# First version of the two-layer graph kernel (adjacency mix with LayerNorm, then affinity attention with LayerNorm): five hand-synchronised engine programs, 16 groups of two graphs, split float32r products

A Trainium2 kernel in raw Bass, reviewed for correctness before it was run.

## The reference

~~~python
import numpy as np
import jax
import jax.numpy as jnp
def _softmax(x, axis=-1):
    return jax.nn.softmax(x, axis=axis)
def _gelu(x):
    return jax.nn.gelu(x, approximate=True)
def _silu(x):
    return jax.nn.silu(x)
def _sigmoid(x):
    return jax.nn.sigmoid(x)
def _layernorm(x, axis=-1, eps=1e-05):
    m = jnp.mean(x, axis=axis, keepdims=True)
    v = jnp.var(x, axis=axis, keepdims=True)
    return (x - m) / jnp.sqrt(v + eps)
def _scatter_add(tgt, idx, src, axis=0):
    return tgt.at[idx].add(src)
def _segment_sum(src, seg, n):
    return jax.ops.segment_sum(src, seg, n)
kernel_name = 'mk_adj_resnorm_d2_adj_r2_773fdf'
def setup_inputs(seed: int=0):
    np.random.seed(seed)
    _w = jnp.asarray
    def _rec_inputs():
        import jax
        import jax.numpy as jnp
        _gk = jax.random.key(seed)
        x = -9.229e-05 + 0.9999 * jax.random.normal(jax.random.fold_in(_gk, 1), (32, 256, 512), jnp.float32)
        _a = jax.random.bernoulli(jax.random.fold_in(_gk, 2), 0.0078125, (256, 256))
        _a = jnp.logical_or(_a, jnp.swapaxes(_a, -1, -2))
        _a = jnp.logical_or(_a, jnp.eye(256, dtype=bool))
        _af = _a.astype(jnp.float32)
        adj = _af
        return (x, adj)
    x, adj = _rec_inputs()
    def _L0_gnn_setup():
        import jax, jax.numpy as jnp
        import numpy as np
        DIM = 199
        K_HOP = 3
        def _khop_support(n, k):
            A = np.eye(n, dtype=np.float64)
            idx = np.arange(n)
            A[idx, (idx + 1) % n] = 1.0
            A[(idx + 1) % n, idx] = 1.0
            S = np.linalg.matrix_power(A, k)
            return (S > 0).astype(np.float32)
        key = jax.random.key(seed)
        kx, kk = jax.random.split(key)
        batch, n, f = (128, DIM, 512)
        x = jax.random.normal(kx, (batch, n, f), dtype=jnp.float32)
        support = jnp.asarray(_khop_support(n, K_HOP))
        limit = float(np.sqrt(6.0 / (n + n)))
        kernel = jax.random.uniform(kk, (n, n), minval=-limit, maxval=limit, dtype=jnp.float32)
        bias = jnp.zeros((f,), dtype=jnp.float32)
        return {'x': x, 'support': support, 'kernel': kernel, 'bias': bias}
    _L0_gnn_all = _L0_gnn_setup()
    _L0_gnn_in = {k: v for k, v in _L0_gnn_all.items() if k in ('bias',)}
    del _L0_gnn_all
    def _L1_gnn_setup():
        import jax, jax.numpy as jnp
        import numpy as np
        EPS = 1e-08
        def _row_stochastic_causal(A, causal_mask):
            A = A * causal_mask
            deg = jnp.maximum(A.sum(axis=-1, keepdims=True), EPS)
            return A / deg
        key = jax.random.key(seed)
        k = jax.random.split(key, 5)
        B, N, D = (4, 1024, 512)
        s = 1.0 / np.sqrt(D)
        h = jax.random.normal(k[0], (B, N, D), dtype=jnp.float32)
        W_lang = jax.random.normal(k[1], (D, D), dtype=jnp.float32) * s
        W_grav = jax.random.normal(k[2], (D, D), dtype=jnp.float32) * s
        W_V = jax.random.normal(k[3], (D, D), dtype=jnp.float32) * s
        W_O = jax.random.normal(k[4], (D, D), dtype=jnp.float32) * s
        causal_mask = jnp.tril(jnp.ones((N, N), dtype=jnp.float32))
        gate_logit = jnp.zeros((), jnp.float32)
        log_sigma = jnp.zeros((), jnp.float32)
        return {'h': h, 'causal_mask': causal_mask, 'W_lang': W_lang, 'W_grav': W_grav, 'W_V': W_V, 'W_O': W_O, 'gate_logit': gate_logit, 'log_sigma': log_sigma}
    _L1_gnn_all = _L1_gnn_setup()
    _L1_gnn_in = {k: v for k, v in _L1_gnn_all.items() if k in ('W_lang', 'W_grav', 'W_V', 'W_O', 'gate_logit', 'log_sigma')}
    del _L1_gnn_all
    return {'x': x, 'adj': adj, 'L0_gnn_bias': _L0_gnn_in['bias'], 'L1_gnn_W_lang': _L1_gnn_in['W_lang'], 'L1_gnn_W_grav': _L1_gnn_in['W_grav'], 'L1_gnn_W_V': _L1_gnn_in['W_V'], 'L1_gnn_W_O': _L1_gnn_in['W_O'], 'L1_gnn_gate_logit': _L1_gnn_in['gate_logit'], 'L1_gnn_log_sigma': _L1_gnn_in['log_sigma']}
def reference(x, adj, L0_gnn_bias, L1_gnn_W_lang, L1_gnn_W_grav, L1_gnn_W_V, L1_gnn_W_O, L1_gnn_gate_logit, L1_gnn_log_sigma):
    import jax
    import jax.numpy as jnp
    def _L0_gnn_ref(x, support, kernel, bias):
        import jax, jax.numpy as jnp
        import numpy as np
        DIM = 199
        K_HOP = 3
        def _khop_support(n, k):
            A = np.eye(n, dtype=np.float64)
            idx = np.arange(n)
            A[idx, (idx + 1) % n] = 1.0
            A[(idx + 1) % n, idx] = 1.0
            S = np.linalg.matrix_power(A, k)
            return (S > 0).astype(np.float32)
        W = support * kernel
        out = jnp.einsum('bnf,nm->bmf', x, W)
        out = out + bias
        return out
    def _L1_gnn_ref(h, causal_mask, W_lang, W_grav, W_V, W_O, gate_logit, log_sigma):
        import jax, jax.numpy as jnp
        import numpy as np
        EPS = 1e-08
        def _row_stochastic_causal(A, causal_mask):
            A = A * causal_mask
            deg = jnp.maximum(A.sum(axis=-1, keepdims=True), EPS)
            return A / deg
        z_l = jnp.einsum('bnd,ed->bne', h, W_lang)
        z_g = jnp.einsum('bnd,ed->bne', h, W_grav)
        v = jnp.einsum('bnd,ed->bne', h, W_V)
        N = h.shape[-2]
        not_eye = 1.0 - jnp.eye(N, dtype=h.dtype)
        zn = z_l / jnp.maximum(jnp.linalg.norm(z_l, axis=-1, keepdims=True), EPS)
        A_l = jnp.maximum(jnp.einsum('bnd,bmd->bnm', zn, zn), 0.0) * not_eye
        sq = jnp.sum(z_g * z_g, axis=-1, keepdims=True)
        d2 = jnp.maximum(sq + jnp.swapaxes(sq, -1, -2) - 2.0 * jnp.einsum('bnd,bmd->bnm', z_g, z_g), 0.0)
        sigma = jnp.exp(log_sigma)
        A_g = jnp.exp(-d2 / (2.0 * sigma * sigma)) * not_eye
        K_l = _row_stochastic_causal(A_l, causal_mask)
        K_g = _row_stochastic_causal(A_g, causal_mask)
        w_l = jax.nn.sigmoid(gate_logit)
        K = w_l * K_l + (1.0 - w_l) * K_g
        out = jnp.einsum('bnm,bmd->bnd', K, v)
        return jnp.einsum('bnd,ed->bne', out, W_O)
    x = _layernorm(x + _L0_gnn_ref(x, adj, adj, L0_gnn_bias), axis=-1)
    x = _layernorm(x + _L1_gnn_ref(x, adj, L1_gnn_W_lang, L1_gnn_W_grav, L1_gnn_W_V, L1_gnn_W_O, L1_gnn_gate_logit, L1_gnn_log_sigma), axis=-1)
    return x
_drawn_inputs = setup_inputs
def setup_inputs(seed=0):
    import zlib
    import numpy as np
    out = dict(_drawn_inputs(seed))
    spreads = {'L0_gnn_bias': (0.0, 0.1)}
    factors = {}
    for name, (base, spread) in spreads.items():
        noise = np.random.default_rng([zlib.crc32(name.encode()), seed]).standard_normal(out[name].shape)
        drawn = base * np.exp(spread * noise) if base else spread * noise
        out[name] = jnp.asarray(drawn.astype(out[name].dtype))
    for name, factor in factors.items():
        out[name] = (out[name] * factor).astype(out[name].dtype)
    return out
~~~

## The kernel

A first version; none has passed the check yet.

The kernel runs both residual and LayerNorm layers over 32 graphs, two graphs per trip. Each engine has its own program, and the stages of neighbouring trips overlap through counting semaphores. Matmul operands are split into a float32r high part and a float32r remainder, and three products stand in for one fp32 product. The residual and `adj*adj` are folded into `mix_w`, and W_V and W_O into one matrix `wvo_s`. Norms come from Gram diagonals, and all eight PSUM banks are reused in a fixed rotation.

~~~python
from contextlib import ExitStack
import concourse.bass as bass
from concourse import mybir
F32 = mybir.dt.float32
F32R = mybir.dt.float32r
ALU = mybir.AluOpType
ACT = mybir.ActivationFunctionType
AX_X = mybir.AxisListType.X
P = 128
LN_EPS = 1e-5
EPS = 1e-8
PRODUCTS = ((0, 0), (0, 1), (1, 0))
def kernel_body(nc, x, adj, bias, w_lang_t, w_grav_t, w_v, w_o_t, gate, log_sigma, out):
    B, N, D = x.shape
    PAIR = 2
    J = N // P
    T = PAIR * J
    C = D // P
    TOK = PAIR * N
    G = B // PAIR
    assert N == 2 * P and D == 512 and TOK == 512 and T == 4 and C == 4 and G >= 4
    x_pairs = x.rearrange("b n f -> (b n) f").rearrange("(g t p) f -> g p t f", t=T, p=P)
    out_pairs = out.rearrange("b n f -> (b n) f").rearrange("(g t p) f -> g p t f", t=T, p=P)
    with ExitStack() as ctx:
        def sb(name, shape, dt=F32):
            return ctx.enter_context(nc.sbuf_tensor(name, shape, dt))
        def sem(name):
            return ctx.enter_context(nc.semaphore(name))
        def split(name, shape):
            return [sb(name + "_hi", shape, F32R), sb(name + "_lo", shape, F32R)]
        x_raw = sb("x_raw", [P, T, D])
        x_s = split("x", [P, T, D])
        mixed = sb("mixed", [P, T, D])
        h_new = sb("h_new", [P, T, D])
        h_res = sb("h_res", [P, T, D])
        h_t = split("h_t", [P, C, TOK])
        zl_t = split("zl_t", [P, C, TOK])
        zg_t = split("zg_t", [P, C, TOK])
        v_s = split("v", [P, T, D])
        y = sb("y", [P, T, D])
        wl_s = split("wl", [P, C, D])
        wg_s = split("wg", [P, C, D])
        wvo_s = split("wvo", [P, C, D])
        mix_s = split("mix", [P, J, N])
        mix_w = sb("mix_w", [P, J, N])
        mask = sb("mask", [P, J, N])
        bias_b = sb("bias_b", [P, D])
        ident = sb("ident", [P, J, P])
        aff = sb("aff", [P, 2, T, N])
        a_l, a_g = aff[:, 0], aff[:, 1]
        k_nm = sb("k_nm", [P, T, N])
        k_t = split("k_t", [P, T, N])
        row_r = sb("row_r", [P, T * P])
        row_sq = sb("row_sq", [P, T * P])
        diag = sb("diag", [P, J, P])
        norm2 = sb("norm2", [P, 2, T])
        guarded = sb("guarded", [P, T])
        r_l = sb("r_l", [P, T])
        deg = sb("deg", [P, 2, T])
        deg_max = sb("deg_max", [P, 2, T])
        deg_inv = sb("deg_inv", [P, 2, T])
        coef = sb("coef", [P, 2, T])
        branch_w = sb("branch_w", [P, 2, T])
        stats1 = sb("stats1", [P, T, 6])
        mv1 = sb("mv1", [P, T, 2])
        rstd1 = sb("rstd1", [P, 4, T])
        stats2 = sb("stats2", [P, T, 6])
        mv2 = sb("mv2", [P, T, 2])
        rstd2 = sb("rstd2", [P, 4, T])
        minus_half = sb("minus_half", [P, T])
        scal = sb("scal", [P, 8])
        d2_scale = scal[:, 7:8]
        bank = [ctx.enter_context(nc.psum_tensor(f"bank{i}", [P, 512], F32)) for i in range(8)]
        wl_raw, wg_raw, wv_raw = mixed[:], h_res[:], y[:]
        wo_raw = aff[:].rearrange("p a t n -> p (a t n)").rearrange("p (c e) -> p c e", c=C)
        ZL, ZG, GRAM_L, KT, GRAM_G = (0, 1, 2, 3), (4, 5, 6, 7), (0, 1), (2, 3), (4, 5)
        AGG, VAL, ROWS, HT, MIX = (6, 7, 2, 3), (6, 7, 2, 3), (0, 1), (4, 5, 6, 7), (0, 1, 2, 3)
        consts_loaded = sem("consts_loaded")
        wl_loaded = sem("wl_loaded")
        wg_loaded = sem("wg_loaded")
        vo_loaded = sem("vo_loaded")
        ident_made = sem("ident_made")
        gates_exp = sem("gates_exp")
        gates_step = sem("gates_step")
        mix_made = sem("mix_made")
        weights_hi = sem("weights_hi")
        weights_split = sem("weights_split")
        wvo_ready = sem("wvo_ready")
        wvo_hi = sem("wvo_hi")
        wvo_split = sem("wvo_split")
        mask_made = sem("mask_made")
        x_loaded = sem("x_loaded")
        x_hi_made = sem("x_hi_made")
        x_split = sem("x_split")
        mix_ready = sem("mix_ready")
        mix_out = sem("mix_out")
        stats1_made = sem("stats1_made")
        mean1_made = sem("mean1_made")
        rstd1_step = sem("rstd1_step")
        h_ready = sem("h_ready")
        h_saved = sem("h_saved")
        ht_ready = sem("ht_ready")
        ht_hi = sem("ht_hi")
        ht_split = sem("ht_split")
        zl_ready = sem("zl_ready")
        zl_hi = sem("zl_hi")
        zl_split = sem("zl_split")
        zg_ready = sem("zg_ready")
        zg_hi = sem("zg_hi")
        zg_split = sem("zg_split")
        gram_l_ready = sem("gram_l_ready")
        gram_g_ready = sem("gram_g_ready")
        diag_cut = sem("diag_cut")
        diag_l = sem("diag_l")
        diag_g = sem("diag_g")
        r_guarded = sem("r_guarded")
        r_made = sem("r_made")
        al_out = sem("al_out")
        ag_out = sem("ag_out")
        rows_ready = sem("rows_ready")
        rows_out = sem("rows_out")
        al_masked = sem("al_masked")
        d2_made = sem("d2_made")
        exp_made = sem("exp_made")
        al_made = sem("al_made")
        ag_made = sem("ag_made")
        coef_step = sem("coef_step")
        al_scaled = sem("al_scaled")
        k_made = sem("k_made")
        kt_ready = sem("kt_ready")
        kt_hi = sem("kt_hi")
        kt_split = sem("kt_split")
        v_ready = sem("v_ready")
        v_hi = sem("v_hi")
        v_split = sem("v_split")
        agg_ready = sem("agg_ready")
        y_sum = sem("y_sum")
        stats2_made = sem("stats2_made")
        mean2_made = sem("mean2_made")
        rstd2_step = sem("rstd2_step")
        y_ready = sem("y_ready")
        stored = sem("stored")
        def later(i):
            return not (isinstance(i, int) and i <= 0)
        block = ctx.enter_context(nc.Block())
        @block.sync
        def _(sp):
            def load_x(k):
                if later(k):
                    sp.wait_ge(x_split, k)
                sp.dma_start(x_raw[:], x_pairs[bass.ds(k, 1)].rearrange("g p t f -> p (g t) f")).then_inc(x_loaded, 16)
            def store(k):
                sp.wait_ge(y_ready, k * T + T)
                sp.dma_start(out_pairs[bass.ds(k, 1)].rearrange("g p t f -> p (g t) f"), y[:]).then_inc(stored, 16)
            load_x(0)
            sp.dma_start(mask[:], adj.rearrange("(j p) m -> p j m", p=P)).then_inc(consts_loaded, 16)
            sp.dma_start(bias_b[:], bias.broadcast_to([P, D])).then_inc(consts_loaded, 16)
            sp.dma_start(scal[:, 0:1], gate.broadcast_to([P, 1])).then_inc(consts_loaded, 16)
            sp.dma_start(scal[:, 1:2], log_sigma.broadcast_to([P, 1])).then_inc(consts_loaded, 16)
            sp.dma_start(wl_raw, w_lang_t.rearrange("(c p) e -> p c e", p=P)).then_inc(wl_loaded, 16)
            sp.dma_start(wg_raw, w_grav_t.rearrange("(c p) e -> p c e", p=P)).then_inc(wg_loaded, 16)
            sp.dma_start(wv_raw, w_v.rearrange("(c p) e -> p c e", p=P)).then_inc(vo_loaded, 16)
            sp.dma_start(wo_raw, w_o_t.rearrange("(c p) e -> p c e", p=P)).then_inc(vo_loaded, 16)
            load_x(1)
            load_x(2)
            load_x(3)
            with sp.Fori(1, G - 3) as i:
                store(i - 1)
                load_x(i + 3)
            for k in range(G - 4, G):
                store(k)
            sp.wait_ge(stored, 16 * G)
        @block.gpsimd
        def _(pool):
            def split_x(k):
                pool.wait_ge(x_loaded, k * 16 + 16)
                if later(k):
                    pool.wait_ge(mix_ready, k * T)
                nc.gpsimd.tensor_copy(x_s[0][:], x_raw[:]).then_inc(x_hi_made, 1)
                pool.wait_ge(x_hi_made, k + 1)
                nc.gpsimd.tensor_tensor(x_s[1][:], x_raw[:], x_s[0][:].bitcast(F32), ALU.subtract).then_inc(x_split, 1)
            def norm_factors(k, mv, f, mean_made, step):
                pool.wait_ge(mean_made, k * T + T)
                nc.gpsimd.tensor_scalar(f[:, 0, :], mv[:, :, 1], LN_EPS, None, ALU.add).then_inc(step, 1)
                nc.gpsimd.tensor_scalar(f[:, 1, :], mv[:, :, 0], -1.0, None, ALU.mult).then_inc(step, 1)
                pool.wait_ge(step, k * 4 + 1)
                nc.gpsimd.tensor_tensor(f[:, 2, :], f[:, 0, :], minus_half[:], ALU.pow).then_inc(step, 1)
                pool.wait_ge(step, k * 4 + 3)
                nc.gpsimd.tensor_tensor(f[:, 3, :], f[:, 1, :], f[:, 2, :], ALU.mult).then_inc(step, 1)
            def lang_norms(i):
                pool.wait_ge(diag_l, i * PAIR + PAIR)
                nc.gpsimd.tensor_scalar(guarded[:], norm2[:, 0, :], EPS * EPS, None, ALU.max).then_inc(r_guarded, 1)
                pool.wait_ge(r_guarded, i + 1)
                if later(i):
                    pool.wait_ge(rows_ready, i * 2)
                nc.gpsimd.tensor_tensor(r_l[:], guarded[:], minus_half[:], ALU.pow).then_inc(r_made, 1)
            def save_h(i):
                if later(i):
                    pool.wait_ge(y_sum, i * T)
                else:
                    pool.wait_ge(weights_split, 2)
                nc.gpsimd.tensor_copy(h_res[:], h_new[:]).then_inc(h_saved, 1)
            def affinity_parts(i):
                for b in range(PAIR):
                    pool.wait_ge(al_out, i * T + J * b + J)
                    if not later(i) and b == 0:
                        pool.wait_ge(mask_made, 1)
                    nc.gpsimd.tensor_tensor(a_l[:, J * b:J * b + J], a_l[:, J * b:J * b + J], mask[:],
                                            ALU.mult).then_inc(al_masked, 1)
                pool.wait_ge(rows_out, i * 2 + 2)
                for b in range(PAIR):
                    pool.wait_ge(ag_out, i * T + J * b + J)
                    for j in range(J):
                        t = J * b + j
                        last = nc.gpsimd.tensor_tensor(a_g[:, t], a_g[:, t], row_sq[:, N * b:N * b + N], ALU.add)
                    last.then_inc(d2_made, 1)
            def body(i, mix_ahead, norm_ahead):
                if norm_ahead:
                    norm_factors(i + 1, mv1, rstd1, mean1_made, rstd1_step)
                if mix_ahead:
                    split_x(i + 2)
                lang_norms(i)
                save_h(i)
                if later(i):
                    norm_factors(i - 1, mv2, rstd2, mean2_made, rstd2_step)
                affinity_parts(i)
            nc.gpsimd.memset(minus_half[:], -0.5)
            nc.gpsimd.memset(branch_w[:], 1.0)
            nc.gpsimd.memset(ident[:], 0.0).then_inc(ident_made, 1)
            pool.wait_ge(ident_made, 1)
            nc.gpsimd.affine_select(out=ident[:], in_=ident[:], compare_op=ALU.not_equal, fill=1.0, base=0,
                                    pattern=[[0, J], [-1, P]], channel_multiplier=1).then_inc(ident_made, 1)
            split_x(0)
            pool.wait_ge(mix_made, 1)
            nc.gpsimd.affine_select(out=mask[:], in_=mask[:], compare_op=ALU.not_equal, fill=0.0, base=0,
                                    pattern=[[P, J], [-1, N]], channel_multiplier=1).then_inc(mask_made, 1)
            norm_factors(0, mv1, rstd1, mean1_made, rstd1_step)
            split_x(1)
            body(0, True, True)
            with pool.Fori(1, G - 2) as i:
                body(i, True, True)
            body(G - 2, False, True)
            body(G - 1, False, False)
            norm_factors(G - 1, mv2, rstd2, mean2_made, rstd2_step)
        @block.scalar
        def _(act):
            def hi(dst, src):
                return nc.scalar.activation(dst, src, ACT.Identity)
            def norm1(k):
                act.wait_ge(rstd1_step, k * 4 + 4)
                if later(k):
                    act.wait_ge(h_saved, k)
                    act.wait_ge(ht_ready, k * C)
                for t in range(T):
                    nc.scalar.activation(h_new[:, t], mixed[:, t], ACT.Identity, bias=rstd1[:, 3, t:t + 1],
                                         scale=rstd1[:, 2, t:t + 1]).then_inc(h_ready, 1)
            def norm2_out(k):
                act.wait_ge(rstd2_step, k * 4 + 4)
                for t in range(T):
                    nc.scalar.activation(y[:, t], y[:, t], ACT.Identity, bias=rstd2[:, 3, t:t + 1],
                                         scale=rstd2[:, 2, t:t + 1]).then_inc(y_ready, 1)
            def ht_his(k):
                if later(k):
                    act.wait_ge(v_ready, k * T)
                for c in range(C):
                    act.wait_ge(ht_ready, k * C + c + 1)
                    hi(h_t[0][:, c], bank[HT[c]][:]).then_inc(ht_hi, 1)
            def val_his(i, ts):
                if later(i):
                    act.wait_ge(agg_ready, i * T)
                for t in ts:
                    act.wait_ge(v_ready, i * T + t + 1)
                    hi(v_s[0][:, t], bank[VAL[t]][:]).then_inc(v_hi, 1)
            def exps(i):
                for b in range(PAIR):
                    act.wait_ge(d2_made, i * PAIR + b + 1)
                    nc.scalar.activation(a_g[:, J * b:J * b + J], a_g[:, J * b:J * b + J], ACT.Exp,
                                         scale=d2_scale).then_inc(exp_made, 1)
            def scale_lang(i):
                act.wait_ge(coef_step, i * 3 + 3)
                for t in range(T):
                    nc.scalar.activation(a_l[:, t], a_l[:, t], ACT.Identity,
                                         scale=coef[:, 0, t:t + 1]).then_inc(al_scaled, 1)
            def kt_his(i):
                if later(i - 1):
                    act.wait_ge(agg_ready, i * T)
                for b in range(PAIR):
                    act.wait_ge(kt_ready, i * PAIR + b + 1)
                    hi(k_t[0][:, J * b:J * b + J], bank[KT[b]][:]).then_inc(kt_hi, 1)
            def body(i, norm_ahead):
                prev = later(i)
                if prev:
                    act.wait_ge(gram_l_ready, i * PAIR)
                for e in range(C):
                    act.wait_ge(zl_ready, i * C + e + 1)
                    hi(zl_t[0][:, e], bank[ZL[e]][:]).then_inc(zl_hi, 1)
                    if prev and e == 0:
                        exps(i - 1)
                if prev:
                    act.wait_ge(gram_g_ready, i * PAIR)
                for e in range(C):
                    act.wait_ge(zg_ready, i * C + e + 1)
                    hi(zg_t[0][:, e], bank[ZG[e]][:]).then_inc(zg_hi, 1)
                    if prev and e == 1:
                        scale_lang(i - 1)
                if prev:
                    kt_his(i - 1)
                act.wait_ge(r_made, i + 1)
                if prev:
                    act.wait_ge(k_made, i * T)
                for t in range(T):
                    nc.scalar.activation(a_l[:, t], bank[GRAM_L[t // J]][:, N * (t % J):N * (t % J) + N], ACT.Relu,
                                         scale=r_l[:, t:t + 1]).then_inc(al_out, 1)
                for t in range(T):
                    act.wait_ge(diag_g, i * PAIR + t // J + 1)
                    nc.scalar.activation(a_g[:, t], bank[GRAM_G[t // J]][:, N * (t % J):N * (t % J) + N],
                                         ACT.Identity, bias=norm2[:, 1, t:t + 1], scale=-2.0).then_inc(ag_out, 1)
                val_his(i, (0, 1))
                if norm_ahead:
                    norm1(i + 1)
                if prev:
                    act.wait_ge(al_made, i * T)
                for n, row in enumerate((row_r, row_sq)):
                    act.wait_ge(rows_ready, i * 2 + n + 1)
                    nc.scalar.copy(row[:], bank[ROWS[n]][:]).then_inc(rows_out, 1)
                val_his(i, (2, 3))
                if norm_ahead:
                    ht_his(i + 1)
                if prev:
                    norm2_out(i - 1)
            act.wait_ge(consts_loaded, 64)
            nc.scalar.activation(scal[:, 2:3], scal[:, 0:1], ACT.Exp, scale=-1.0).then_inc(gates_exp, 1)
            nc.scalar.activation(scal[:, 3:4], scal[:, 1:2], ACT.Exp).then_inc(gates_exp, 1)
            act.wait_ge(wl_loaded, 16)
            hi(wl_s[0][:], wl_raw).then_inc(weights_hi, 1)
            act.wait_ge(wg_loaded, 16)
            hi(wg_s[0][:], wg_raw).then_inc(weights_hi, 1)
            norm1(0)
            for c in range(C):
                act.wait_ge(wvo_ready, c + 1)
                hi(wvo_s[0][:, c], bank[HT[c]][:]).then_inc(wvo_hi, 1)
            ht_his(0)
            body(0, True)
            with act.Fori(1, G - 1) as i:
                body(i, True)
            body(G - 1, False)
            exps(G - 1)
            scale_lang(G - 1)
            kt_his(G - 1)
            norm2_out(G - 1)
        @block.vector
        def _(dve):
            def lo(dst, src, hi_part):
                return nc.vector.tensor_tensor(dst, src, hi_part.bitcast(F32), ALU.subtract)
            def layer_stats(k, t, src, stats, mv, summed, stats_made, mean_made):
                dve.wait_ge(summed, k * T + t + 1)
                nc.vector.bn_stats(stats[:, t, :], src[:, t]).then_inc(stats_made, 1)
                dve.wait_ge(stats_made, k * T + t + 1)
                nc.vector.bn_aggr(mv[:, t, :], stats[:, t, :]).then_inc(mean_made, 1)
            def mix_outs(k):
                for t in range(T):
                    dve.wait_ge(mix_ready, k * T + t + 1)
                    if later(k):
                        dve.wait_ge(h_ready, (k - 1) * T + t + 1)
                    nc.vector.tensor_tensor(mixed[:, t], bank[MIX[t]][:], bias_b[:], ALU.add).then_inc(mix_out, 1)
                    layer_stats(k, t, mixed, stats1, mv1, mix_out, stats1_made, mean1_made)
            def ht_los(k):
                for c in range(C):
                    dve.wait_ge(ht_hi, k * C + c + 1)
                    lo(h_t[1][:, c], bank[HT[c]][:], h_t[0][:, c]).then_inc(ht_split, 1)
            def lang_affinity(i):
                dve.wait_ge(rows_out, i * 2 + 1)
                for t in range(T):
                    dve.wait_ge(al_masked, i * PAIR + t // J + 1)
                    nc.vector.scalar_tensor_tensor(a_l[:, t], a_l[:, t], 1.0, row_r[:, N * (t // J):N * (t // J) + N],
                                                   ALU.mult, ALU.mult, accum_out=deg[:, 0, t:t + 1]).then_inc(al_made, 1)
            def grav_affinity(i):
                for t in range(T):
                    dve.wait_ge(exp_made, i * PAIR + t // J + 1)
                    nc.vector.scalar_tensor_tensor(a_g[:, t], a_g[:, t], 1.0, mask[:, t % J],
                                                   ALU.min, ALU.mult, accum_out=deg[:, 1, t:t + 1]).then_inc(ag_made, 1)
            def degrees(i):
                dve.wait_ge(al_made, i * T + T)
                dve.wait_ge(ag_made, i * T + T)
                nc.vector.tensor_scalar(deg_max[:], deg[:], EPS, None, ALU.max).then_inc(coef_step, 1)
                dve.wait_ge(coef_step, i * 3 + 1)
                nc.vector.reciprocal(deg_inv[:], deg_max[:]).then_inc(coef_step, 1)
                dve.wait_ge(coef_step, i * 3 + 2)
                nc.vector.tensor_tensor(coef[:], deg_inv[:], branch_w[:], ALU.mult).then_inc(coef_step, 1)
            def build_k(i):
                if later(i - 1):
                    dve.wait_ge(kt_ready, i * PAIR)
                dve.wait_ge(coef_step, i * 3 + 3)
                for t in range(T):
                    dve.wait_ge(al_scaled, i * T + t + 1)
                    nc.vector.scalar_tensor_tensor(k_nm[:, t], a_g[:, t], coef[:, 1, t:t + 1], a_l[:, t],
                                                   ALU.mult, ALU.add).then_inc(k_made, 1)
            def diagonals(i, which, banks, ready, done):
                for b in range(PAIR):
                    dve.wait_ge(ready, i * PAIR + b + 1)
                    blocks = bank[banks[b]][:].rearrange("p (a c) -> p a c", c=P)[:, 0:4:3, :]
                    nc.vector.tensor_tensor(diag[:], blocks, ident[:], ALU.mult).then_inc(diag_cut, 1)
                    dve.wait_ge(diag_cut, i * 2 * PAIR + which * PAIR + b + 1)
                    nc.vector.reduce_sum(norm2[:, which, J * b:J * b + J], diag[:], axis=AX_X).then_inc(done, 1)
            def kt_los(i):
                for b in range(PAIR):
                    dve.wait_ge(kt_hi, i * PAIR + b + 1)
                    lo(k_t[1][:, J * b:J * b + J], bank[KT[b]][:].rearrange("p (j n) -> p j n", j=J),
                       k_t[0][:, J * b:J * b + J]).then_inc(kt_split, 1)
            def residuals(i):
                dve.wait_ge(h_saved, i + 1)
                if later(i):
                    dve.wait_ge(stored, i * 16)
                for t in range(T):
                    dve.wait_ge(agg_ready, i * T + t + 1)
                    nc.vector.tensor_tensor(y[:, t], bank[AGG[t]][:], h_res[:, t], ALU.add).then_inc(y_sum, 1)
                    layer_stats(i, t, y, stats2, mv2, y_sum, stats2_made, mean2_made)
            def body(i, mix_ahead, norm_ahead):
                prev = later(i)
                for e in range(C):
                    dve.wait_ge(zl_hi, i * C + e + 1)
                    lo(zl_t[1][:, e], bank[ZL[e]][:], zl_t[0][:, e]).then_inc(zl_split, 1)
                    if prev and e == 0:
                        lang_affinity(i - 1)
                    if prev and e == 1:
                        grav_affinity(i - 1)
                        degrees(i - 1)
                for e in range(C):
                    dve.wait_ge(zg_hi, i * C + e + 1)
                    lo(zg_t[1][:, e], bank[ZG[e]][:], zg_t[0][:, e]).then_inc(zg_split, 1)
                    if prev and e == 1:
                        build_k(i - 1)
                if prev:
                    dve.wait_ge(r_guarded, i)
                diagonals(i, 0, GRAM_L, gram_l_ready, diag_l)
                if prev:
                    kt_los(i - 1)
                    dve.wait_ge(ag_out, i * T)
                    dve.wait_ge(rows_ready, i * 2)
                diagonals(i, 1, GRAM_G, gram_g_ready, diag_g)
                if prev:
                    residuals(i - 1)
                for t in range(T):
                    dve.wait_ge(v_hi, i * T + t + 1)
                    lo(v_s[1][:, t], bank[VAL[t]][:], v_s[0][:, t]).then_inc(v_split, 1)
                if norm_ahead:
                    ht_los(i + 1)
                if mix_ahead:
                    mix_outs(i + 2)
            dve.wait_ge(consts_loaded, 64)
            nc.vector.tensor_tensor(mix_w[:], mask[:], mask[:], ALU.mult).then_inc(mix_made, 1)
            dve.wait_ge(mix_made, 1)
            dve.wait_ge(ident_made, 2)
            mix_diag = mix_w[:].rearrange("p j (a c) -> p (j a) c", c=P)[:, 0:4:3, :]
            nc.vector.tensor_tensor(mix_diag, mix_diag, ident[:], ALU.add).then_inc(mix_made, 1)
            dve.wait_ge(mix_made, 2)
            nc.vector.tensor_copy(mix_s[0][:], mix_w[:]).then_inc(mix_made, 1)
            dve.wait_ge(mix_made, 3)
            lo(mix_s[1][:], mix_w[:], mix_s[0][:]).then_inc(mix_made, 1)
            dve.wait_ge(gates_exp, 2)
            nc.vector.tensor_scalar(scal[:, 4:5], scal[:, 2:3], 1.0, None, ALU.add).then_inc(gates_step, 1)
            nc.vector.tensor_tensor(scal[:, 5:6], scal[:, 3:4], scal[:, 3:4], ALU.mult).then_inc(gates_step, 1)
            dve.wait_ge(gates_step, 2)
            nc.vector.reciprocal(scal[:, 2:3], scal[:, 4:5]).then_inc(gates_step, 1)
            nc.vector.reciprocal(scal[:, 6:7], scal[:, 5:6]).then_inc(gates_step, 1)
            dve.wait_ge(gates_step, 4)
            nc.vector.tensor_scalar(branch_w[:, 0], branch_w[:, 0], scal[:, 2:3], None, ALU.mult).then_inc(gates_step, 1)
            nc.vector.tensor_scalar(d2_scale, scal[:, 6:7], -0.5, None, ALU.mult).then_inc(gates_step, 1)
            dve.wait_ge(gates_step, 5)
            nc.vector.tensor_scalar(branch_w[:, 1], branch_w[:, 0], -1.0, 1.0, ALU.mult, ALU.add).then_inc(gates_step, 1)
            dve.wait_ge(gates_step, 7)
            dve.wait_ge(weights_hi, 1)
            lo(wl_s[1][:], wl_raw, wl_s[0][:]).then_inc(weights_split, 1)
            dve.wait_ge(weights_split, 1)
            mix_outs(0)
            dve.wait_ge(weights_hi, 2)
            lo(wg_s[1][:], wg_raw, wg_s[0][:]).then_inc(weights_split, 1)
            for c in range(C):
                dve.wait_ge(wvo_hi, c + 1)
                lo(wvo_s[1][:, c], bank[HT[c]][:], wvo_s[0][:, c]).then_inc(wvo_split, 1)
            ht_los(0)
            mix_outs(1)
            body(0, True, True)
            with dve.Fori(1, G - 2) as i:
                body(i, True, True)
            body(G - 2, False, True)
            body(G - 1, False, False)
            lang_affinity(G - 1)
            grav_affinity(G - 1)
            degrees(G - 1)
            build_k(G - 1)
            kt_los(G - 1)
            residuals(G - 1)
        @block.tensor
        def _(pe):
            def product(dst, steps):
                n = 0
                for lhs, rhs in steps:
                    for a, b in PRODUCTS:
                        last = nc.tensor.matmul(dst, lhs(a), rhs(b), start=(n == 0), stop=(n == 3 * len(steps) - 1))
                        n += 1
                return last
            def mix(t):
                b, m = t // J, t % J
                steps = [(lambda s, j=j: mix_s[s][:, j, P * m:P * m + P], lambda s, j=j: x_s[s][:, J * b + j, :])
                         for j in range(J)]
                product(bank[MIX[t]][:], steps).then_inc(mix_ready, 1)
            def transpose_h(c):
                for t in range(T):
                    last = nc.tensor.transpose(bank[HT[c]][:, P * t:P * t + P], h_new[:, t, P * c:P * c + P],
                                               ident[:, 0])
                last.then_inc(ht_ready, 1)
            def projection(banks, e, w, ready):
                steps = [(lambda s, c=c: w[s][:, c, P * e:P * e + P], lambda s, c=c: h_t[s][:, c, :]) for c in range(C)]
                product(bank[banks[e]][:], steps).then_inc(ready, 1)
            def gram(banks, z, ready):
                for b in range(PAIR):
                    for j in range(J):
                        q = J * b + j
                        steps = [(lambda s, c=c: z[s][:, c, P * q:P * q + P], lambda s, c=c: z[s][:, c, N * b:N * b + N])
                                 for c in range(C)]
                        last = product(bank[banks[b]][:, N * j:N * j + N], steps)
                    last.then_inc(ready, 1)
            def value(t):
                steps = [(lambda s, c=c: h_t[s][:, c, P * t:P * t + P], lambda s, c=c: wvo_s[s][:, c, :]) for c in range(C)]
                product(bank[VAL[t]][:], steps).then_inc(v_ready, 1)
            def rows(i):
                pe.wait_ge(r_made, i + 1)
                pe.wait_ge(diag_g, i * PAIR + PAIR)
                for n, column in enumerate((r_l[:], norm2[:, 1, :])):
                    pe.wait_ge(al_out, i * T + J * n + J)
                    for t in range(T):
                        last = nc.tensor.transpose(bank[ROWS[n]][:, P * t:P * t + P],
                                                   column[:, t:t + 1].to_broadcast([P, P]), ident[:, 0])
                    last.then_inc(rows_ready, 1)
            def transpose_k(i):
                for b in range(PAIR):
                    pe.wait_ge(k_made, i * T + J * b + J)
                    for m in range(J):
                        for j in range(J):
                            last = nc.tensor.transpose(bank[KT[b]][:, N * m + P * j:N * m + P * j + P],
                                                       k_nm[:, J * b + j, P * m:P * m + P], ident[:, 0])
                    last.then_inc(kt_ready, 1)
            def aggregate(i):
                pe.wait_ge(v_split, i * T + T)
                for t in range(T):
                    b, j = t // J, t % J
                    pe.wait_ge(kt_split, i * PAIR + b + 1)
                    steps = [(lambda s, m=m: k_t[s][:, J * b + m, P * j:P * j + P], lambda s, m=m: v_s[s][:, J * b + m, :])
                             for m in range(J)]
                    product(bank[AGG[t]][:], steps).then_inc(agg_ready, 1)
            def body(i, mix_ahead, norm_ahead):
                prev = later(i)
                pe.wait_ge(ht_split, i * C + C)
                if not prev:
                    pe.wait_ge(weights_split, 1)
                for e in range(C):
                    if norm_ahead:
                        pe.wait_ge(mix_out, i * T + T + e + 1)
                    elif e < 2:
                        pe.wait_ge(rows_out, i * 2 - 1 + e)
                    else:
                        pe.wait_ge(v_split, i * T - T + e + 1)
                    projection(ZL, e, wl_s, zl_ready)
                if not prev:
                    pe.wait_ge(weights_split, 2)
                for e in range(C):
                    projection(ZG, e, wg_s, zg_ready)
                pe.wait_ge(zl_split, i * C + C)
                gram(GRAM_L, zl_t, gram_l_ready)
                if prev:
                    transpose_k(i - 1)
                pe.wait_ge(zg_split, i * C + C)
                gram(GRAM_G, zg_t, gram_g_ready)
                if prev:
                    aggregate(i - 1)
                for t in range(T):
                    if prev:
                        pe.wait_ge(y_sum, i * T - T + t + 1)
                    value(t)
                    if t == 1:
                        rows(i)
                if norm_ahead:
                    pe.wait_ge(h_ready, i * T + 2 * T)
                    for c in range(C):
                        if c < 2:
                            pe.wait_ge(ag_out, i * T + J * c + J)
                        else:
                            pe.wait_ge(v_split, i * T + c - 1)
                        transpose_h(c)
                if mix_ahead:
                    pe.wait_ge(x_split, i + 3)
                    for t in range(T):
                        if t < 2:
                            pe.wait_ge(rows_out, i * 2 + t + 1)
                        else:
                            pe.wait_ge(v_split, i * T + t + 1)
                        mix(t)
            pe.wait_ge(mix_made, 4)
            pe.wait_ge(x_split, 1)
            for t in range(T):
                mix(t)
            pe.wait_ge(vo_loaded, 32)
            for c in range(C):
                for v in range(C):
                    last = nc.tensor.matmul(bank[HT[c]][:], wv_raw[:, v, P * c:P * c + P], wo_raw[:, v, :],
                                            start=(v == 0), stop=(v == C - 1))
                last.then_inc(wvo_ready, 1)
            pe.wait_ge(h_ready, T)
            for c in range(C):
                pe.wait_ge(wvo_split, c + 1)
                transpose_h(c)
            pe.wait_ge(x_split, 2)
            for t in range(T):
                pe.wait_ge(mix_out, t + 1)
                mix(t)
            body(0, True, True)
            with pe.Fori(1, G - 2) as i:
                body(i, True, True)
            body(G - 2, False, True)
            body(G - 1, False, False)
            pe.wait_ge(v_split, G * T)
            transpose_k(G - 1)
            aggregate(G - 1)
    return nc
def kernel(x, adj, L0_gnn_bias, L1_gnn_W_lang, L1_gnn_W_grav, L1_gnn_W_V, L1_gnn_W_O, L1_gnn_gate_logit,
           L1_gnn_log_sigma):
    import numpy as np
    import concourse.bacc as bacc
    from concourse.bass_utils import run_bass_kernel_spmd
    arrays = {
        "x": np.ascontiguousarray(x),
        "adj": np.ascontiguousarray(adj),
        "bias": np.ascontiguousarray(L0_gnn_bias).reshape(1, -1),
        "w_lang_t": np.ascontiguousarray(np.asarray(L1_gnn_W_lang).T),
        "w_grav_t": np.ascontiguousarray(np.asarray(L1_gnn_W_grav).T),
        "w_v": np.ascontiguousarray(L1_gnn_W_V),
        "w_o_t": np.ascontiguousarray(np.asarray(L1_gnn_W_O).T),
        "gate": np.ascontiguousarray(L1_gnn_gate_logit).reshape(1, 1),
        "log_sigma": np.ascontiguousarray(L1_gnn_log_sigma).reshape(1, 1),
    }
    nc = bacc.Bacc("TRN2", target_bir_lowering=False, num_devices=1)
    args = [nc.dram_tensor(name, a.shape, F32, kind="ExternalInput").ap() for name, a in arrays.items()]
    out = nc.dram_tensor("out", arrays["x"].shape, F32, kind="ExternalOutput").ap()
    kernel_body(nc, *args, out)
    return run_bass_kernel_spmd(nc, [arrays], core_ids=[0]).results[0]["out"]
~~~

## The check

The check is the build for the chip, then a run in the instruction-level simulator with its race detector on. The run must end, and the outputs must be finite and agree with the reference within bounds. The ways it can end:

A. it passes
B. a data race: two accesses to the same memory (SBUF, PSUM or DRAM) that nothing orders, a PSUM bank conflict among them
C. a semaphore race: a wait that different increments can meet, or an increment or clear that is not ordered with a wait and can change what the wait sees
D. deadlock or hang: instructions wait on each other for ever, whether the build finds the cycle, the simulator stops, or the run times out
E. NaN or inf turns up in an output or on the way
F. wrong values: finite, but they differ from the reference by more than the check allows
G. a read of memory that was never written or still holds another tile's data, or an access out of bounds
H. the build refuses the kernel: no space, an operand or instruction that the hardware rules do not allow, or a check of the builder such as low-precision accumulation
I. the chip stops the program with an error

## The review, before the run

**Space.** The large SBUF tensors sum to 208,896 bytes per partition and the small ones add about 0.7 KiB. That is about 204.7 KiB against the roughly 208 KiB which the Trainium skill (SBUF page) gives as usable. It fits narrowly. PSUM is exactly eight banks, and about 65 semaphores are used.

**PSUM rotation.**
- Banks 0–3: MIX(i+1) is drained (`mix_out, i*T+T+e+1`) before ZL(i). `zl_split` precedes GRAM_L in 0,1 and KT in 2,3.
- ROWS waits `al_out` and `r_made`. `r_made` implies `diag_l`, so both readers of GRAM_L are done.
- AGG in banks 2,3 needs the second `kt_split`. VAL waits `y_sum`. MIX(i+2) waits `rows_out` or `v_split`.
- Banks 4–7: `ht_split` precedes ZG, `zg_split` precedes GRAM_G and AGG, and `ag_out` or `v_split` precedes the next HT.
- The last trip has no mix. Its ZL waits `rows_out, i*2-1+e` and `v_split, i*T-T+e+1`, which name the true previous occupants.
- ACT and DVE never read one bank together. Each `lo` waits for its `hi`, Relu waits `r_made`, and the `a_g` pass waits `diag_g`.
- The two groups in one GRAM bank run one after the other, so the second `start` clears bits that are no longer needed.

**SBUF reuse.**
- `x_raw` waits `x_split >= k`; `x_s` waits `mix_ready >= k*T`.
- `h_new` waits `h_saved` and `ht_ready`; `h_res` waits `y_sum`; `y` waits `stored`.
- `a_l` and `a_g` wait `k_made`; `k_nm` waits `kt_ready`; `k_t` and `v_s` wait `agg_ready`.
- `row_sq` has no direct wait, but ACT passed `d2_made` of the previous trip in `exps(i-1)`.
- `rstd1` and `mv1` are protected through `h_ready`, and `rstd2` and `mv2` through `stored`.
- The weight staging in `mixed`, `h_res`, `y` and `aff` is released by `weights_split` or by PE order.
- `diag` is rewritten after `reduce_sum` with DVE program order alone. This is a same-engine write after read on an in-order engine, so it should be accepted.
- The `minus_half` and `branch_w` memsets have no increment. The later `ident_made` increment on the same engine covers them.

**Counts and deadlock.** Loads 0–3 precede the SP loop. Trips 1..12 store 0..11 and load 4..15, and four stores follow. `split_x(i+2)` needs `load_x(i+2)`, which follows `store(i-2)`; that needs `norm2_out(i-2)` at the end of ACT `body(i-1)`, so no cycle closes. In trip i, `build_k(i-1)` leads to `transpose_k`, `kt_his`, `kt_los`, `aggregate`, `y_sum`, `save_h(i)` and `norm1(i+1)`, and each step lies ahead in its own queue. At runtime i=1 some waits ask for 0 and pass. Shared DMA semaphores are awaited only at full totals (64 and 32), and successive x loads and stores are serialised.

**Numerics.** The diagonal of `mix_w` becomes adj²+1, which supplies the residual. `min(exp, 1)` equals clamping d2 at zero. Far pairs underflow to 0, and `deg` is clamped at 1e-8. `wvo` equals W_Vᵀ W_Oᵀ. Block transposes, row broadcasts and the 0:4:3 diagonal slices index correctly. The dropped low-by-low product is negligible.

**Least trust.** `hi(k_t[0][:, J * b:J * b + J], bank[KT[b]][:])` pairs a [128,2,256] output with a [128,512] input, while the matching `lo` rearranges the bank. The element counts and order agree, so the result is right unless the builder insists on equal shapes for an activation. The next concern is `ALU.pow` in a GpSimd `tensor_tensor`, followed by `accum_out` on `scalar_tensor_tensor`, which is taken to sum. These are builder questions rather than ordering ones.

Chances: A 57%, B 9%, C 3%, D 4%, E 2%, F 5%, G 2%, H 17%, I 1%.

Forecast: A

## The result

The version failed with a data race.

~~~text
RaceCondition: Single-core race (core 0)
WRITE(diag) without proper synchronization with prior op READ(diag) which is DVE instruction #55, but this WRITE is only synchronized with DVE instructions through #54.
Prior Instruction I-728 : DVE TensorReduce wait:S[diag_cut]>=1 out=[dt.float32@norm2_set:[[8, 128], [1, 2]]] in=[dt.float32@diag_set:[[256, 128], [128, 2], [1, 128]]] op=AluOpType.add axis=AxisListType.X  update:S[diag_l]++1
Current Instruction I-730 : DVE TensorTensor wait:S[gram_l_ready]>=2 out=[dt.float32@diag_set:[[256, 128], [1, 256]]] in=[dt.float32@bank1_set:[[512, 128], [384, 2], [1, 128]], dt.float32@ident_set:[[256, 128], [1, 256]]] op=AluOpType.mult  update:S[diag_cut]++1
~~~

## The repair

A later version passed the same check. Against the failing version:

~~~diff
--- before.py
+++ after.py
@@ -52,7 +52,7 @@
         k_t = split("k_t", [P, T, N])
         row_r = sb("row_r", [P, T * P])
         row_sq = sb("row_sq", [P, T * P])
-        diag = sb("diag", [P, J, P])
+        diag = sb("diag", [P, 2 * PAIR, J, P])
         norm2 = sb("norm2", [P, 2, T])
         guarded = sb("guarded", [P, T])
         r_l = sb("r_l", [P, T])
@@ -176,11 +176,13 @@
                 pool.wait_ge(x_loaded, k * 16 + 16)
                 if later(k):
                     pool.wait_ge(mix_ready, k * T)
+                pool.nop(nofuse=True)
                 nc.gpsimd.tensor_copy(x_s[0][:], x_raw[:]).then_inc(x_hi_made, 1)
                 pool.wait_ge(x_hi_made, k + 1)
                 nc.gpsimd.tensor_tensor(x_s[1][:], x_raw[:], x_s[0][:].bitcast(F32), ALU.subtract).then_inc(x_split, 1)
             def norm_factors(k, mv, f, mean_made, step):
                 pool.wait_ge(mean_made, k * T + T)
+                pool.nop(nofuse=True)
                 nc.gpsimd.tensor_scalar(f[:, 0, :], mv[:, :, 1], LN_EPS, None, ALU.add).then_inc(step, 1)
                 nc.gpsimd.tensor_scalar(f[:, 1, :], mv[:, :, 0], -1.0, None, ALU.mult).then_inc(step, 1)
                 pool.wait_ge(step, k * 4 + 1)
@@ -189,6 +191,7 @@
                 nc.gpsimd.tensor_tensor(f[:, 3, :], f[:, 1, :], f[:, 2, :], ALU.mult).then_inc(step, 1)
             def lang_norms(i):
                 pool.wait_ge(diag_l, i * PAIR + PAIR)
+                pool.nop(nofuse=True)
                 nc.gpsimd.tensor_scalar(guarded[:], norm2[:, 0, :], EPS * EPS, None, ALU.max).then_inc(r_guarded, 1)
                 pool.wait_ge(r_guarded, i + 1)
                 if later(i):
@@ -199,6 +202,7 @@
                     pool.wait_ge(y_sum, i * T)
                 else:
                     pool.wait_ge(weights_split, 2)
+                pool.nop(nofuse=True)
                 nc.gpsimd.tensor_copy(h_res[:], h_new[:]).then_inc(h_saved, 1)
             def affinity_parts(i):
                 for b in range(PAIR):
@@ -356,6 +360,7 @@
                 dve.wait_ge(summed, k * T + t + 1)
                 nc.vector.bn_stats(stats[:, t, :], src[:, t]).then_inc(stats_made, 1)
                 dve.wait_ge(stats_made, k * T + t + 1)
+                dve.nop(nofuse=True)
                 nc.vector.bn_aggr(mv[:, t, :], stats[:, t, :]).then_inc(mean_made, 1)
             def mix_outs(k):
                 for t in range(T):
@@ -396,12 +401,14 @@
                     nc.vector.scalar_tensor_tensor(k_nm[:, t], a_g[:, t], coef[:, 1, t:t + 1], a_l[:, t],
                                                    ALU.mult, ALU.add).then_inc(k_made, 1)
             def diagonals(i, which, banks, ready, done):
+                if later(i):
+                    dve.wait_ge(done, i * PAIR)
                 for b in range(PAIR):
                     dve.wait_ge(ready, i * PAIR + b + 1)
                     blocks = bank[banks[b]][:].rearrange("p (a c) -> p a c", c=P)[:, 0:4:3, :]
-                    nc.vector.tensor_tensor(diag[:], blocks, ident[:], ALU.mult).then_inc(diag_cut, 1)
+                    nc.vector.tensor_tensor(diag[:, which * PAIR + b], blocks, ident[:], ALU.mult).then_inc(diag_cut, 1)
                     dve.wait_ge(diag_cut, i * 2 * PAIR + which * PAIR + b + 1)
-                    nc.vector.reduce_sum(norm2[:, which, J * b:J * b + J], diag[:], axis=AX_X).then_inc(done, 1)
+                    nc.vector.reduce_sum(norm2[:, which, J * b:J * b + J], diag[:, which * PAIR + b], axis=AX_X).then_inc(done, 1)
             def kt_los(i):
                 for b in range(PAIR):
                     dve.wait_ge(kt_hi, i * PAIR + b + 1)
~~~

## Which parts matter

Each of these was run through the same check:

- the repair without its part at lines 179 to 179 (from `nc.gpsimd.tensor_copy(x_s[0][:], x_raw[:]).then_inc(x_hi_made, 1)`) of the failing version: passed the check
- the repair without its part at lines 184 to 192 (from `nc.gpsimd.tensor_scalar(f[:, 0, :], mv[:, :, 1], LN_EPS, None, ALU.add`) of the failing version: passed the check
- the repair without its part at lines 202 to 202 (from `nc.gpsimd.tensor_copy(h_res[:], h_new[:]).then_inc(h_saved, 1)`) of the failing version: passed the check
- the repair without its part at lines 359 to 359 (from `nc.vector.bn_aggr(mv[:, t, :], stats[:, t, :]).then_inc(mean_made, 1)`) of the failing version: passed the check
- only the part of the repair at lines 55 to 55 (from `diag = sb("diag", [P, J, P])`) of the failing version: was refused by the build ("AssertionError: tensor_tensor free size mismatch: AP[0] has 1024 elements per partition, AP[1] has 256 elements per partition /   line 351, in kernel_body: @block.vector /   line 483, in _: body(0, True, True)")
- only the part of the repair at lines 399 to 404 (from `for b in range(PAIR):`) of the failing version: was refused by the build ("AssertionError: tensor_tensor free size mismatch: AP[0] has 128 elements per partition, AP[1] has 256 elements per partition /   line 351, in kernel_body: @block.vector /   line 485, in _: body(0, True, True)")

## Why

The fault is in `diagonals`, where one scratch tile serves every pass: `diag = sb("diag", [P, J, P])`. For each graph `b`, a multiply writes `diag[:]`, and then `reduce_sum` reads it. The next pass writes the same bytes again.

Between a reduce and the next multiply of the same call, the DVE program has one wait: `dve.wait_ge(ready, i * PAIR + b + 1)`. That wait counts PE's Gram products. PE issues the second Gram without waiting for `diag_l`, so the wait says nothing about the reduce. The reduce does increment `diag_l`, but DVE never waits on that semaphore; Pool does, in `lang_norms`.

The message can be counted out, numbering DVE instructions from 1 in code order:
- The constants take 11, the low part of `wl_s` makes 12, and `mix_outs(0)` (four times add, `bn_stats`, `bn_aggr`) reaches 24.
- The low part of `wg_s` is 25, the four `wvo_s` parts reach 29, `ht_los(0)` reaches 33, and `mix_outs(1)` reaches 45.
- In `body(0, True, True)`, four `zl_t` and four `zg_t` low parts reach 53.
- The multiply for `b = 0` is 54, its reduce is 55, and the multiply for `b = 1` is 56.

So the race is in trip 0 with `which = 0`. The prior reduce carries `wait:S[diag_cut]>=1`, which proves that 54 has finished. The current multiply carries `wait:S[gram_l_ready]>=2`, which proves nothing about 55. That is the tool's "only synchronized with DVE instructions through #54".

By the same reading, the first `which = 1` multiply of the trip, and the second, also overwrite `diag` without a wait on the reduce before them. The tool stopped at the first case.

Two parts of the repair belong together. The tile becomes `[P, 2 * PAIR, J, P]`, and each pass uses `diag[:, which * PAIR + b]`. The four passes of a trip then touch disjoint slices, so no pass overwrites what an earlier one in that trip reads. This removes the conflict and does not merely hide it.

Neither part builds alone. The larger tile without the index gives 1024 elements against 256, and the index without the larger tile gives 128 against 256. The tile grows by 3 KiB per partition, and the repaired version built.

The index change comes with `dve.wait_ge(done, i * PAIR)` for later trips. It orders the previous trip's reduces before their slices are reused. Its need is not settled, because no run shown removed it on its own. Reading the code, DVE already waits on `r_guarded`, which Pool raises after `diag_l`, and on `ag_out`, which ACT raises after `diag_g`. Those waits seem to order the trips already (not run).

The `nop(nofuse=True)` lines in `split_x`, `norm_factors`, `lang_norms`, `save_h` and `layer_stats` touch nothing of `diag`. Each such part was taken out alone, with those of `norm_factors` and `lang_norms` taken out together, and the check still passed. Taking all of them out at once was not run.

A single-tile repair that waits on the previous reduce before each overwrite would also follow from the message (not run).

## On a chip

Nothing shown settles whether a chip would be harmed. The Trainium skill (VectorE page) reports measured stale data for an unguarded read after a write between consecutive Vector instructions, but it gives no measurement of this case, a write after a read. In-order issue makes harm look unlikely, but that is inference; the run shows only the checker's objection.

## The review in hindsight

The review found the exact place and waved it through: "`diag` is rewritten after `reduce_sum` with DVE program order alone. This is a same-engine write after read on an in-order engine, so it should be accepted." It assumed that in-order issue counts as ordering for the race detector.

The code gave a reason for doubt. Just above the reduce it waits on DVE's own `diag_cut`, so program order was not trusted there for the read after the write. Listing the waits between the reduce and the next multiply would have left only `gram_l_ready`. PE raises that without any wait on `diag_l`.

The skill's VectorE page also says the pipeline drain is no data-visibility fence; its measurements there are of reads after writes, but it was a ground for keeping the point open. Instead it got one line. The place of least trust was given to the shape of `hi(k_t[0]...)` and to `ALU.pow`, neither of which the repair touches, and B got 9%.

The space figure of about 204.7 KiB agrees with the declared shapes to within 0.1 KiB, and the cross-engine reuse it traced was left unchanged by the repair.

## What to carry to other kernels

In hand-synchronised code, treat an overwrite of a scratch tile by the engine that last read it as needing a wait that implies that read finished, such as one on its own increment, or an explicit drain of that engine, or a separate slice whose own later reuse is checked in the same way. The race detector refused program order alone here. For each reuse, list the waits between the last reader and the next writer, and ask whether any of them implies that the reader finished; a wait on another engine's unrelated product does not. When a scratch tile is split into slices, change its shape and its indices together: here each alone was refused by the build.
